# A change to a kernel

A Trainium2 kernel in raw Bass. Each change is traced through the code before it is run; then its result is given, and at the end why.

## The inputs

From the reference program:

~~~python
kernel_name = 'mk_gnn_resnorm_d1_gnn_r64_16dd03'
_drawn_inputs = setup_inputs
def setup_inputs(seed: int=0):
    np.random.seed(seed)
    _w = jnp.asarray
    def _rec_inputs():
        import jax
        import jax.numpy as jnp
        _gk = jax.random.key(seed)
        x = -0.0001006 + 1 * jax.random.normal(jax.random.fold_in(_gk, 1), (100000, 96), jnp.float32)
        src = jax.random.randint(jax.random.fold_in(_gk, 2), (25000,), 0, 100000, jnp.int32)
        dst = jax.random.randint(jax.random.fold_in(_gk, 3), (25000,), 0, 100000, jnp.int32)
        _o = jnp.argsort(dst, stable=True)
        src = src[_o]
        dst = dst[_o]
        edge_attr_32 = 0.000196303 + 1.00016 * jax.random.normal(jax.random.fold_in(_gk, 11), (25000, 32), jnp.float32)
        return (x, src, dst, edge_attr_32)
    x, src, dst, edge_attr_32 = _rec_inputs()
    def _L0_gnn_setup():
        import jax, jax.numpy as jnp
        import numpy as np
        N, E = (50000, 12500)
        DIN = DOUT = 96
        DE = 32
        def _egnn_conv(x, src, dst, edge_attr, W_msg, W_edge, W_root, b):
            msg = x[src] @ W_msg + edge_attr @ W_edge
            agg = jax.ops.segment_max(msg, dst, num_segments=x.shape[0])
            agg = jnp.where(jnp.isneginf(agg), 0.0, agg)
            return agg + x @ W_root + b
        key = jax.random.key(seed)
        ks = jax.random.split(key, 10)
        rn = lambda k, sh, sc: jax.random.normal(k, sh, jnp.float32) * sc
        return {'X': rn(ks[0], (N, DIN), 1.0), 'edge_index': jax.random.randint(ks[1], (2, E), 0, N, jnp.int32), 'edge_attr': rn(ks[2], (E, DE), 1.0), 'W1_msg': rn(ks[3], (DIN, DOUT), DIN ** (-0.5)), 'W1_edge': rn(ks[4], (DE, DOUT), DE ** (-0.5)), 'W1_root': rn(ks[5], (DIN, DOUT), DIN ** (-0.5)), 'b1': jnp.zeros((DOUT,), jnp.float32), 'W2_msg': rn(ks[6], (DOUT, DOUT), DOUT ** (-0.5)), 'W2_edge': rn(ks[7], (DE, DOUT), DE ** (-0.5)), 'W2_root': rn(ks[8], (DOUT, DOUT), DOUT ** (-0.5)), 'b2': jnp.zeros((DOUT,), jnp.float32)}
    _L0_gnn_all = _L0_gnn_setup()
    _L0_gnn_in = {k: v for k, v in _L0_gnn_all.items() if k in ('W1_msg', 'W1_edge', 'W1_root', 'b1', 'W2_msg', 'W2_edge', 'W2_root', 'b2')}
    del _L0_gnn_all
    return {'x': x, 'src': src, 'dst': dst, 'edge_attr_32': edge_attr_32, 'L0_gnn_W1_msg': _L0_gnn_in['W1_msg'], 'L0_gnn_W1_edge': _L0_gnn_in['W1_edge'], 'L0_gnn_W1_root': _L0_gnn_in['W1_root'], 'L0_gnn_b1': _L0_gnn_in['b1'], 'L0_gnn_W2_msg': _L0_gnn_in['W2_msg'], 'L0_gnn_W2_edge': _L0_gnn_in['W2_edge'], 'L0_gnn_W2_root': _L0_gnn_in['W2_root'], 'L0_gnn_b2': _L0_gnn_in['b2']}
def setup_inputs(seed=0):
    import zlib
    import numpy as np
    out = dict(_drawn_inputs(seed))
    spreads = {'L0_gnn_b1': (0.0, 0.1), 'L0_gnn_b2': (0.0, 0.1)}
    factors = {}
    for name, (base, spread) in spreads.items():
        noise = np.random.default_rng([zlib.crc32(name.encode()), seed]).standard_normal(out[name].shape)
        drawn = base * np.exp(spread * noise) if base else spread * noise
        out[name] = jnp.asarray(drawn.astype(out[name].dtype))
    for name, factor in factors.items():
        out[name] = (out[name] * factor).astype(out[name].dtype)
    return out
~~~

## The kernel

This version passes the check below. Parts that the changes do not touch are left out, as marked.

~~~python
import concourse.bass as bass
from concourse import mybir
from contextlib import ExitStack
P = 128
N, D = 100000, 96
E, DE = 25000, 32
TPC = 4
CH = TPC * P
NCH = -(-E // CH)
EP = NCH * CH
NT = NCH * TPC
NB = -(-N // CH)
LAG = 3
TAIL_P = (N - (NB - 1) * CH) // TPC
R = 4
STORE_LAG = R + 3
FAR = 1 << 20
FMAX = 3.4028234663852886e38
EPS = 1e-5
SLOPE = 0.01
ZCOL = 1500
NZ = N * D // (P * ZCOL)
assert N * D % (P * ZCOL) == 0 and NZ == NCH + 1 and NB == 4 * NCH and NCH % R == 1
class Step:
    def __init__(self, q, a, b):
        self.q, self.a, self.b = q, a, b
    @property
    def at(self):
        return self.q * self.a + self.b
    def before(self, k):
        return Step(self.q, self.a, self.b - k)
    def slot(self, n):
        assert self.a % n == 0
        return self.b % n
    def turn(self, n):
        assert self.a % n == 0
        return self.q * (self.a // n) + self.b // n
    def reached(self, k):
        return self.a * (self.q if isinstance(self.q, int) else 1) + self.b >= k
def each_chunk(eng, step, after_first=None):
    for s in range(R):
        step(0, s)
    if after_first:
        after_first()
    with eng.Fori(1, NCH // R) as q:
        for s in range(R):
            step(q, s)
    step(NCH // R, 0, last=True)
def chunk(q, s):
    return Step(q, R, s)
def block_a(q, s, t):
    return Step(q, 2 * R, 2 * s + t)
def block_s(q, s, t):
    return Step(q, 2 * R, 2 * NCH + 2 * s + t)
LAST_CHUNK = Step(NCH // R, R, 0)
LAST_BLOCK = Step(0, R, NB - 1)
def gnn_kernel(nc, x, xt, src, dst, dst_next, dst_row, dst_prev, eat,
               w1m, w1e, w1r, b1, w2m, w2e, w2r, b2, out):
    f32 = mybir.dt.float32
    i32 = mybir.dt.int32
    ALU = mybir.AluOpType
    ACT = mybir.ActivationFunctionType
    ds = bass.ds
    table = nc.dram_tensor("agg1_table", (N, D), f32, kind="Internal").ap()
    mask_row = nc.dram_tensor("mask_row", (P, NT), f32, kind="Internal").ap()
    root_keep = nc.dram_tensor("root_keep", (NCH, D, CH), f32, kind="Internal").ap()
    c1d_keep = nc.dram_tensor("c1d_keep", (NCH, D, CH), f32, kind="Internal").ap()
    xd_keep = nc.dram_tensor("xd_keep", (NCH, P, TPC * D), f32, kind="Internal").ap()
# ... lines 69 to 73 left out
    with ctx:
        def sb(name, shape, dt=f32):
            return ctx.enter_context(nc.sbuf_tensor(name, shape, dt))
        def pb(name, shape):
            return ctx.enter_context(nc.psum_tensor(name, shape, f32))
        def sem(name):
            return ctx.enter_context(nc.semaphore(name))
        def sems(name, n):
            return [sem(f"{name}{i}") for i in range(n)]
# ... lines 83 to 85 left out
        wr1 = sb("wr1", [D + 1, D])
        wr2 = sb("wr2", [D + 1, D])
# ... lines 88 to 106 left out
        rt1 = sb("rt1", [D, R, CH])
        mx2 = sb("mx2", [D, 2, CH])
        xd = sb("xd", [D, 2, CH])
        c1d = sb("c1d", [D, R, CH])
        yd = sb("yd", [D, 2, CH])
        yn = sb("yn", [P, 2, TPC * D])
        nat = sb("nat", [P, NT * D])
        stage = sb("stage", [P, 2, TPC * D])
        xtb = sb("xtb", [D + 1, R, CH])
        c1t = sb("c1t", [D + 1, 2, CH])
        c2t = sb("c2t", [D, 2, CH])
        ob = sb("ob", [P, R, TPC * D])
        stat = sb("stat", [P, 4, TPC, 6])
        mv = sb("mv", [P, 4, TPC, 2])
# ... lines 121 to 128 left out
        ps_1 = pb("ps_1", [P, CH])
        ps_2 = pb("ps_2", [P, CH])
        ps_y = [pb(f"ps_y{k}", [P, CH]) for k in range(2)]
        s_const = sem("s_const")
        s_index = sem("s_index")
        s_ident0 = sem("s_ident0")
        s_ident = sem("s_ident")
        s_zero = sem("s_zero")
        s_epsc = sem("s_epsc")
        s_ones = sem("s_ones")
        s_prep = sem("s_prep")
        s_mask_w = sem("s_mask_w")
        s_cleared = sem("s_cleared")
        l_src = sems("l_src", R)
        l_dst = sems("l_dst", R)
        l_ea = sems("l_ea", R)
        l_mask = sems("l_mask", R)
        l_xt = sems("l_xt", R)
        l_rt = sems("l_rt", R)
        l_c1d = sems("l_c1d", R)
        l_xd = sems("l_xd", R)
        k_rt = sems("k_rt", R)
        k_c1d = sems("k_c1d", R)
# ... lines 152 to 159 left out
        a_scan = sem("a_scan")
        a_r = sem("a_r")
        a_rc = sem("a_rc")
# ... lines 163 to 169 left out
        a_c1 = sem("a_c1")
# ... lines 171 to 181 left out
        d_1 = sem("d_1")
        d_e1 = sem("d_e1")
        d_c1 = sem("d_c1")
        d_2 = sem("d_2")
        d_e2 = sem("d_e2")
        d_c2 = sem("d_c2")
        d_y = sem("d_y")
        d_n = sem("d_n")
        ln = [dict(stats=sem(f"ln_stats{k}"), mv=sem(f"ln_mv{k}"), std=sem(f"ln_std{k}"),
                   rstd=sem(f"ln_rstd{k}"), shift=sem(f"ln_shift{k}"), done=sem(f"ln_done{k}")) for k in "de"]
        DENSE, EDGE = 0, 1
        block = ctx.enter_context(nc.Block())
        def cols(j):
            return slice(j * P, (j + 1) * P)
        def row(j):
            return slice(j * D, (j + 1) * D)
# ... lines 198 to 204 left out
            def gather(rows, where, which, c, e, landed):
                for r in range(TPC):
                    nc.gpsimd.indirect_dma_start(
                        out=where[:, e.slot(R), row(r)], out_offset=None, in_=rows,
                        in_offset=bass.IndirectOffsetOnAxis(ap=now_gat[:, c.slot(R), which, r:r + 1], axis=0),
                    ).then_inc(landed[e.slot(R)], 16)
            def scatter(rows, e):
                for r in range(TPC):
                    nc.gpsimd.indirect_dma_start(
                        out=rows,
                        out_offset=bass.IndirectOffsetOnAxis(ap=now_end[:, e.slot(R), r:r + 1], axis=0),
                        in_=stage[:, e.slot(2), row(r)], in_offset=None, bounds_check=N - 1,
                        oob_is_err=False).then_inc(sc[e.slot(2)], 16)
            pool.wait_ge(s_index, 5 * 16)
            pool.wait_ge(s_prep, 6)
            def stage_gather(c):
                nc.gpsimd.tensor_copy(now_gat[:, c.slot(R), :, :], gat_i[:, :, ds(c.at * TPC, TPC)])\
                  .then_inc(s_now, 1)
            def stage_end(c, e):
                nc.gpsimd.tensor_copy(now_end[:, e.slot(R), :], end_i[:, ds(c.at * TPC, TPC)])\
                  .then_inc(s_end, 1)
# ... lines 226 to 287 left out
        def _(sp):
# ... lines 289 to 299 left out
            sp.dma_start(mask_row, row_m[:, :]).then_inc(s_mask_w, 16)
            sp.wait_ge(s_mask_w, 16)
            def load_block(d):
                if d.reached(R):
                    sp.wait_ge(d_y, d.before(R - 1).at)
                sp.dma_start(xtb[0:D, d.slot(R), :], xt[ds(d.at, 1), :, :].rearrange("o d e -> d (o e)"))\
                  .then_inc(l_xt[d.slot(R)], 16)
            def store_block(d):
                if d.reached(0):
                    sp.wait_ge(ln[DENSE]["done"], d.at + 1)
                    sp.dma_start(out_b[ds(d.at, 1), :, :].rearrange("o p f -> p (o f)"),
                                 ob[:, d.slot(R), :]).then_inc(o_st[d.slot(R)], 16)
            def load_edges(c, e, used, scanned):
                k = e.slot(R)
                if c.reached(R):
                    sp.wait_ge(used, c.before(R - 1).at)
                    sp.wait_ge(scanned, c.before(R - 1).at)
                sp.dma_start(xe[D:P, k, :], eat[ds(c.at, 1), :, :].rearrange("o d e -> d (o e)"))\
                  .then_inc(l_ea[k], 16)
                sp.dma_start(mask[:, k, :],
                             mask_c[ds(c.at, 1), :, :].rearrange("c o e -> (c o) e").to_broadcast([D, CH]))\
                  .then_inc(l_mask[k], 16)
            def keep(where, c, what, ready, kept):
                if c.reached(0):
                    k = c.slot(R)
                    sp.wait_ge(ready, c.at + 1)
                    sp.dma_start(where[ds(c.at, 1), :, :].rearrange("o d e -> d (o e)"), what[:, k, :])\
                      .then_inc(kept[k], 16)
            def back(where, c, what, read, landed):
                k = c.slot(R)
                if c.reached(R):
                    sp.wait_ge(read, c.before(R - 1).at)
                sp.dma_start(what[:, k, :], where[ds(c.at, 1), :, :].rearrange("o d e -> d (o e)"))\
                  .then_inc(landed[k], 16)
            def keep_own(c):
                if c.reached(0):
                    k = c.slot(R)
                    sp.wait_ge(l_dst[k], 64 * c.turn(R) + 64)
                    sp.dma_start(xd_keep[ds(c.at, 1), :, :].rearrange("o d e -> d (o e)"), g_dst[:, k, :])\
                      .then_inc(k_xd[k], 16)
            def step_a(q, s, last=False):
                c, d0, d1 = chunk(q, s), block_a(q, s, 0), block_a(q, s, 1)
                load_edges(c, c, a_r, a_scan)
                load_block(d0)
                store_block(d0.before(STORE_LAG))
                keep_own(c.before(R - 1))
                keep(root_keep, c.before(R), rt1, a_rc, k_rt)
                load_block(d1)
                store_block(d1.before(STORE_LAG))
                keep(c1d_keep, c.before(R), c1d, a_c1, k_c1d)
            each_chunk(sp, step_a)
            def keep_last():
                for i in range(R - 1, -1, -1):
                    if i < R - 1:
                        keep_own(LAST_CHUNK.before(i))
                    keep(root_keep, LAST_CHUNK.before(i), rt1, a_rc, k_rt)
                    keep(c1d_keep, LAST_CHUNK.before(i), c1d, a_c1, k_c1d)
            def step_s(q, s, last=False):
                for t in range(2):
                    d = block_s(q, s, t)
                    load_block(d)
                    store_block(d.before(STORE_LAG))
            each_chunk(sp, step_s, after_first=keep_last)
            for k in range(R):
                for kept in (k_rt, k_c1d, k_xd):
                    sp.wait_ge(kept[k], 16 * ((NCH + R - 1 - k) // R))
            sp.wait_ge(a_r, NCH)
            sp.wait_ge(a_own, NCH)
            def step_b(q, s, last=False):
                c = chunk(q, s)
                back(root_keep, c, rt1, b_c1, l_rt)
                back(c1d_keep, c, c1d, b_r, l_c1d)
                load_edges(c, Step(q, R, NCH + s), b_m, b_scan)
                back(xd_keep, c, g_dst, e_y, l_xd)
            def store_last():
                for i in range(STORE_LAG - 1, 0, -1):
                    store_block(LAST_BLOCK.before(i))
                sp.wait_ge(ln[DENSE]["done"], NB)
                sp.dma_start(out_tail, ob[0:TAIL_P, LAST_BLOCK.slot(R), :])\
                  .then_inc(o_st[LAST_BLOCK.slot(R)], 16)
# ... lines 380 to 383 left out
        def _(pe):
# ... lines 385 to 387 left out
            def forward(ps, rows, done):
                for r in range(TPC):
                    last = nc.tensor.transpose(ps[0:D, cols(r)], rows[:, row(r)], ident[:, :])
                last.then_inc(done, 1)
            def back(ps, t, done):
                for r in range(TPC):
                    last = nc.tensor.transpose(ps[:, row(r)], t[:, cols(r)], ident[0:D, 0:D])
                last.then_inc(done, 1)
            def product(ps, w, t, done):
                nc.tensor.matmul(ps[0:D, :], w, t, start=True, stop=True).then_inc(done, 1)
            def dense_1(d):
                pe.wait_ge(l_xt[d.slot(R)], 16 * d.turn(R) + 16)
                if d.reached(1):
                    pe.wait_ge(d_e1, d.at)
                product(ps_1, wr1[:, :], xtb[:, d.slot(R), :], d_1)
            def dense_2(d):
                pe.wait_ge(d_c1, d.at + 1)
                if d.reached(1):
                    pe.wait_ge(d_e2, d.at)
                product(ps_2, wr2[:, :], c1t[:, d.slot(2), :], d_2)
            def dense_2b(d):
                if d.reached(0):
                    dense_2(d)
            def dense_back(d):
                if d.reached(0):
                    pe.wait_ge(d_y, d.at + 1)
                    if d.reached(2):
                        pe.wait_ge(ln[DENSE]["done"], d.before(1).at)
                    back(ps_y[d.slot(2)], c2t[:, d.slot(2), :], d_n)
            def maxima_back(c):
                if c.reached(0):
                    pe.wait_ge(a_scan, c.at + 1)
                    if c.reached(1):
                        pe.wait_ge(a_nc, c.at)
                    back(ps_n, mx1[:, c.slot(2), :], a_n)
            def step_a(q, s, last=False):
                c, d0, d1 = chunk(q, s), block_a(q, s, 0), block_a(q, s, 1)
                k, u = c.slot(R), c.slot(2)
                pe.wait_ge(l_src[k], 64 * c.turn(R) + 64)
                if c.reached(1):
                    pe.wait_ge(a_xd, c.at)
                forward(ps_t, g_src[:, k, :], a_t)
                dense_1(d0)
                dense_2b(d0.before(1))
                pe.wait_ge(l_dst[k], 64 * c.turn(R) + 64)
                pe.wait_ge(a_xe, c.at + 1)
                forward(ps_t, g_dst[:, k, :], a_own)
                maxima_back(c.before(1))
                dense_back(d0.before(2))
                pe.wait_ge(l_ea[k], 16 * c.turn(R) + 16)
                if c.reached(1):
                    pe.wait_ge(a_scan, c.at)
                product(ps_m, wm1[:, :], xe[:, k, :], a_m)
                if c.reached(1):
                    pe.wait_ge(a_z1, c.at)
                product(ps_r, wr1[0:D, :], xe[0:D, k, :], a_r)
                dense_1(d1)
                dense_2(d0)
                pe.wait_ge(a_xd, c.at + 1)
                pe.wait_ge(a_rc, c.at + 1)
                product(ps_r, wr1[0:D, :], xd[:, u, :], a_r1)
                dense_back(d1.before(2))
            each_chunk(pe, step_a)
            def step_s(q, s, last=False):
                for t in range(2):
                    d = block_s(q, s, t)
                    dense_1(d)
                    dense_2(d.before(1))
                    dense_back(d.before(2))
            maxima_back(LAST_CHUNK)
            each_chunk(pe, step_s)
            dense_2(LAST_BLOCK)
            dense_back(LAST_BLOCK.before(1))
            dense_back(LAST_BLOCK)
            pe.wait_ge(a_xd, NCH)
            pe.wait_ge(a_z1, NCH)
            pe.wait_ge(a_nc, NCH)
            def sums_back(c):
                if c.reached(0):
                    pe.wait_ge(b_z2, c.at + 1)
                    if c.reached(1):
                        pe.wait_ge(b_nc, c.at)
                    back(ps_n, yd[:, c.slot(2), :], b_n)
            def step_b(q, s, last=False):
# ... lines 472 to 482 left out
                pe.wait_ge(b_c1, c.at + 1)
                pe.wait_ge(l_ea[e.slot(R)], 16 * e.turn(R) + 16)
                if c.reached(1):
                    pe.wait_ge(b_scan, c.at)
                product(ps_m, wm2[:, :], xe[:, e.slot(R), :], b_m)
            each_chunk(pe, step_b)
            sums_back(LAST_CHUNK)
        @block.scalar
        def _(act):
            act.wait_ge(s_zero, 1)
            act.wait_ge(s_epsc, 1)
            def clear(i):
                act.dma_start(table_z[ds(i, 1), :, :].rearrange("o p c -> p (o c)"), zero[:, :])\
                   .then_inc(s_cleared, 16)
            def copy(to, of, done):
                nc.scalar.activation(to, of, ACT.Copy).then_inc(done, 1)
            def norm_std(kind, i):
                k = 2 * kind + i.slot(2)
                act.wait_ge(ln[kind]["mv"], i.at + 1)
                if i.reached(2):
                    act.wait_ge(ln[kind]["rstd"], i.before(1).at)
                nc.scalar.activation(std[:, k, :], mv[:, k, :, 1], ACT.Sqrt,
                                     bias=epsc[:, :]).then_inc(ln[kind]["std"], 1)
            def dense_e1(d):
                act.wait_ge(d_1, d.at + 1)
                if d.reached(2):
                    act.wait_ge(d_2, d.before(1).at)
                copy(c1t[0:D, d.slot(2), :], ps_1[0:D, :], d_e1)
            def dense_e2(d):
                if not d.reached(0):
                    return
                act.wait_ge(d_2, d.at + 1)
                if d.reached(2):
                    act.wait_ge(d_n, d.before(1).at)
                copy(c2t[:, d.slot(2), :], ps_2[0:D, :], d_e2)
            def dense_std(d):
                if d.reached(0):
                    norm_std(DENSE, d)
            def dense_norm(d):
                if d.reached(0):
                    k = d.slot(2)
                    act.wait_ge(ln[DENSE]["shift"], d.at + 1)
                    if d.reached(R):
                        act.wait_ge(o_st[d.slot(R)], 16 * d.turn(R))
                    for r in range(TPC):
                        last = nc.scalar.activation(
                            ob[:, d.slot(R), row(r)], ps_y[k][:, row(r)], ACT.Identity,
                            bias=shift[:, k, r:r + 1], scale=rstd[:, k, r:r + 1])
                    last.then_inc(ln[DENSE]["done"], 1)
            def maxima(c):
                if c.reached(0):
                    act.wait_ge(a_n, c.at + 1)
                    copy(nat[:, ds(c.at * TPC * D, TPC * D)], ps_n[:, 0:TPC * D], a_nc)
            def step_a(q, s, last=False):
                c, d0, d1 = chunk(q, s), block_a(q, s, 0), block_a(q, s, 1)
                k, u = c.slot(R), c.slot(2)
                act.wait_ge(a_t, c.at + 1)
                if c.reached(R):
                    act.wait_ge(a_r, c.before(R - 1).at)
                copy(xe[0:D, k, :], ps_t[0:D, :], a_xe)
                clear(c.at)
                dense_e1(d0)
                dense_e2(d0.before(1))
                act.wait_ge(a_own, c.at + 1)
                if c.reached(2):
                    act.wait_ge(a_r1, c.before(1).at)
                copy(xd[:, u, :], ps_t[0:D, :], a_xd)
                maxima(c.before(1))
                dense_norm(d0.before(3))
                dense_std(d0.before(2))
                act.wait_ge(a_r, c.at + 1)
                if c.reached(R):
                    act.wait_ge(k_rt[k], 16 * c.turn(R))
                copy(rt1[:, k, :], ps_r[0:D, :], a_rc)
                dense_e1(d1)
                dense_e2(d0)
                dense_norm(d1.before(3))
                dense_std(d1.before(2))
            clear(NZ - 1)
            each_chunk(act, step_a)
            maxima(LAST_CHUNK)
            def step_s(q, s, last=False):
                c = chunk(q, s)
                act.wait_ge(a_nc, c.at + 1)
                if c.reached(2):
                    act.wait_ge(sc[c.slot(2)], 64 * c.turn(2))
                copy(stage[:, c.slot(2), :], nat[:, ds(c.at * TPC * D, TPC * D)], s_stage)
                for t in range(2):
                    d = block_s(q, s, t)
                    dense_e1(d)
                    dense_e2(d.before(1))
                    dense_norm(d.before(3))
                    dense_std(d.before(2))
            each_chunk(act, step_s)
            dense_e2(LAST_BLOCK)
            dense_norm(LAST_BLOCK.before(2))
            dense_std(LAST_BLOCK.before(1))
            dense_norm(LAST_BLOCK.before(1))
            dense_std(LAST_BLOCK)
            dense_norm(LAST_BLOCK)
            def sums(c):
                if c.reached(0):
                    act.wait_ge(b_n, c.at + 1)
                    if c.reached(2):
                        act.wait_ge(ln[EDGE]["done"], c.before(1).at)
                    copy(yn[:, c.slot(2), :], ps_n[:, 0:TPC * D], b_nc)
                    norm_std(EDGE, c)
            each_chunk(act, lambda q, s, last=False: sums(chunk(q, s).before(1)))
            sums(LAST_CHUNK)
            act.wait_ge(s_cleared, 16 * NZ)
        @block.vector
        def _(dve):
            V = nc.vector
# ... lines 596 to 609 left out
            dve.wait_ge(s_const, 10 * 16)
            def leaky(to, of, done):
                V.scalar_tensor_tensor(out=to, in0=of, scalar=SLOPE, in1=of,
                                       op0=ALU.mult, op1=ALU.max).then_inc(done, 1)
            def scan(c, mx, mk, done):
                if c.reached(1):
                    dve.wait_ge(done, c.at)
                    first = mx[:, c.before(1).slot(2), CH - 1:CH]
                else:
                    first = 0.0
                V.tensor_tensor_scan(mx[:, c.slot(2), :], mask[:, mk, :], ps_m[0:D, :], first,
                                     ALU.min, ALU.max).then_inc(done, 1)
            def dense_c1(d):
                dve.wait_ge(d_e1, d.at + 1)
                leaky(c1t[0:D, d.slot(2), :], c1t[0:D, d.slot(2), :], d_c1)
            def dense_c2(d):
                if not d.reached(0):
                    return
                dve.wait_ge(d_e2, d.at + 1)
                leaky(c2t[:, d.slot(2), :], c2t[:, d.slot(2), :], d_c2)
            def dense_x(d):
                if not d.reached(0):
                    return
                dve.wait_ge(d_c2, d.at + 1)
                dve.wait_ge(l_xt[d.slot(R)], 16 * d.turn(R) + 16)
                t = c2t[:, d.slot(2), :]
                V.tensor_tensor(t, t, xtb[0:D, d.slot(R), :], ALU.add).then_inc(d_y, 1)
            def norm_stats(kind, i, rows):
                k = 2 * kind + i.slot(2)
                sm = ln[kind]
                if i.reached(2):
                    dve.wait_ge(sm["mv"], i.before(1).at)
                for r in range(TPC):
                    last = V.bn_stats(stat[:, k, r, :], rows(r))
                last.then_inc(sm["stats"], 1)
            def norm_aggr(kind, i):
                if not i.reached(0):
                    return
                k = 2 * kind + i.slot(2)
                sm = ln[kind]
                dve.wait_ge(sm["stats"], i.at + 1)
                if i.reached(2):
                    dve.wait_ge(sm["done"], i.before(1).at)
                V.memset(idle[:, :], 0.0)
                for r in range(TPC):
                    last = V.bn_aggr(mv[:, k, r, :], stat[:, k, r, :])
                last.then_inc(sm["mv"], 1)
            def norm_rstd(kind, i):
                k = 2 * kind + i.slot(2)
                sm = ln[kind]
                dve.wait_ge(sm["std"], i.at + 1)
                if i.reached(2):
                    dve.wait_ge(sm["done"], i.before(1).at)
                V.reciprocal(rstd[:, k, :], std[:, k, :]).then_inc(sm["rstd"], 1)
            def dense_stats(d):
                if d.reached(0):
                    dve.wait_ge(d_n, d.at + 1)
                    norm_stats(DENSE, d, lambda r: ps_y[d.slot(2)][:, row(r)])
            def dense_rstd(d):
                if d.reached(0):
                    norm_rstd(DENSE, d)
            def dense_shift(d):
                if d.reached(0):
                    k = d.slot(2)
                    dve.wait_ge(ln[DENSE]["rstd"], d.at + 1)
                    V.scalar_tensor_tensor(out=shift[:, k, :], in0=mv[:, k, :, 0], scalar=-1.0,
                                           in1=rstd[:, k, :], op0=ALU.mult, op1=ALU.mult)\
                     .then_inc(ln[DENSE]["shift"], 1)
            def step_a(q, s, last=False):
                c, d0, d1 = chunk(q, s), block_a(q, s, 0), block_a(q, s, 1)
                k, u = c.slot(R), c.slot(2)
                dense_rstd(d0.before(3))
                dense_c1(d0)
                dense_shift(d0.before(3))
                dense_c2(d0.before(1))
                dense_stats(d0.before(2))
                dense_x(d0.before(1))
                norm_aggr(DENSE, d0.before(2))
                dve.wait_ge(a_m, c.at + 1)
                dve.wait_ge(l_mask[k], 16 * c.turn(R) + 16)
                if c.reached(2):
                    dve.wait_ge(a_n, c.before(1).at)
                    dve.wait_ge(a_z1, c.before(1).at)
                scan(c, mx1, k, a_scan)
                dense_rstd(d1.before(3))
                dense_c1(d1)
                dense_shift(d1.before(3))
                dense_c2(d0)
                dense_stats(d1.before(2))
                dense_x(d0)
                dve.wait_ge(a_r1, c.at + 1)
                dve.wait_ge(a_scan, c.at + 1)
                if c.reached(R):
                    dve.wait_ge(k_c1d[k], 16 * c.turn(R))
                V.scalar_tensor_tensor(out=c1d[:, k, :], in0=ps_r[0:D, :], scalar=b1c[:, 0:1],
                                       in1=mx1[:, u, :], op0=ALU.add, op1=ALU.add).then_inc(a_z1, 1)
                norm_aggr(DENSE, d1.before(2))
                dve.wait_ge(a_z1, c.at + 1)
                leaky(c1d[:, k, :], c1d[:, k, :], a_c1)
            each_chunk(dve, step_a)
            def step_s(q, s, last=False):
                for t in range(2):
                    d = block_s(q, s, t)
                    dense_rstd(d.before(3))
                    dense_c1(d)
                    dense_shift(d.before(3))
                    dense_c2(d.before(1))
                    dense_stats(d.before(2))
                    dense_x(d.before(1))
                    norm_aggr(DENSE, d.before(2))
            each_chunk(dve, step_s)
            dense_rstd(LAST_BLOCK.before(2))
            dense_c2(LAST_BLOCK)
            dense_shift(LAST_BLOCK.before(2))
            dense_stats(LAST_BLOCK.before(1))
            dense_x(LAST_BLOCK)
            norm_aggr(DENSE, LAST_BLOCK.before(1))
            dense_stats(LAST_BLOCK)
            dense_rstd(LAST_BLOCK.before(1))
            dense_shift(LAST_BLOCK.before(1))
            norm_aggr(DENSE, LAST_BLOCK)
            dense_rstd(LAST_BLOCK)
            dense_shift(LAST_BLOCK)
            def edge_rstd(c):
                if c.reached(0):
                    norm_rstd(EDGE, c)
            def edge_norm(c):
                if c.reached(0):
                    e = Step(c.q, c.a, NCH + c.b)
                    dve.wait_ge(ln[EDGE]["rstd"], c.at + 1)
                    dve.wait_ge(sc[e.slot(2)], 64 * e.turn(2))
                    for r in range(TPC):
                        last = V.tensor_scalar(stage[:, e.slot(2), row(r)], yn[:, c.slot(2), row(r)],
                                               mv[:, 2 + c.slot(2), r, 0:1], rstd[:, 2 + c.slot(2), r:r + 1],
                                               ALU.subtract, ALU.mult)
                    last.then_inc(ln[EDGE]["done"], 1)
            def edge_c2(c):
                if c.reached(0):
                    dve.wait_ge(b_nc, c.at + 1)
                    leaky(yn[:, c.slot(2), :], yn[:, c.slot(2), :], e_c2)
            def edge_x(c):
                if c.reached(0):
                    dve.wait_ge(e_c2, c.at + 1)
                    dve.wait_ge(l_xd[c.slot(R)], 16 * c.turn(R) + 16)
                    t = yn[:, c.slot(2), :]
                    V.tensor_tensor(t, t, g_dst[:, c.slot(R), :], ALU.add).then_inc(e_y, 1)
            def edge_stats(c):
                if c.reached(0):
                    dve.wait_ge(e_y, c.at + 1)
                    norm_stats(EDGE, c, lambda r: yn[:, c.slot(2), row(r)])
            def step_b(q, s, last=False):
# ... lines 761 to 774 left out
                dve.wait_ge(b_m, c.at + 1)
                dve.wait_ge(l_mask[e.slot(R)], 16 * e.turn(R) + 16)
                if c.reached(2):
                    dve.wait_ge(b_z2, c.before(1).at)
# ... lines 779 to 783 left out
                    dve.wait_ge(b_n, c.before(1).at)
                V.scalar_tensor_tensor(out=yd[:, u, :], in0=ps_r[0:D, :], scalar=b2c[:, 0:1],
                                       in1=mx2[:, u, :], op0=ALU.add, op1=ALU.add).then_inc(b_z2, 1)
                norm_aggr(EDGE, c.before(1))
            each_chunk(dve, step_b)
            edge_rstd(LAST_CHUNK.before(1))
            edge_norm(LAST_CHUNK.before(1))
# ... lines 791 to 796 left out
def kernel(x, src, dst, edge_attr_32, L0_gnn_W1_msg, L0_gnn_W1_edge, L0_gnn_W1_root, L0_gnn_b1,
# ... lines 798 to 807 left out
    xt = np.zeros((NB * CH, D), np.float32)
    xt[:N] = x
    xt = xt.reshape(NB, P, TPC, D).transpose(0, 3, 2, 1).reshape(NB, D, CH)
# ... lines 811 to 821 left out
    for name, a in arrays.items():
        a = np.ascontiguousarray(a)
        feed[f"in_{name}"] = a
        args[name] = nc.dram_tensor(f"in_{name}", a.shape, mybir.dt.from_np(a.dtype), kind="ExternalInput").ap()
    out = nc.dram_tensor("out_0", (N, D), mybir.dt.float32, kind="ExternalOutput").ap()
# ... lines 827 to 829 left out
~~~

## The check

Each version is built for the chip and then run in the instruction-level simulator with its race detector on. The run must end, and the outputs must be finite and agree with the reference within bounds. A version can fail by a data race, a semaphore race, a deadlock, NaN or inf, wrong values, a read of memory that it has not written, or a refusal by the build. The simulator fills memory that was never written with NaN and refuses most reads of bytes that still belong to an earlier tile. The race detector takes semaphore waits and drains, with what follows from them, as order. Queue order serves between TensorE's matmuls and transposes, except in the row-tile case below; on another engine it does not order a compute instruction's write after an earlier compute instruction's read, whatever the distance. It also counts as data races, when nothing orders them, two engines on one PSUM bank and 32-partition quadrant, reads included; two matmuls from different row tiles of one tiling mode into one bank and quadrant; and two Pool instructions in which different Q7 cores both read or both write the same 16 partitions, the cores being counted from each operand's start partition. A wait on an engine's compute instruction covers its earlier compute instructions. Most reads of SBUF or PSUM bytes last written under another tensor's name are refused, padding included.

## Change 1, to the kernel above

~~~diff
--- before.py
+++ after.py
@@ -13,7 +13,8 @@
 LAG = 3
 TAIL_P = (N - (NB - 1) * CH) // TPC
 R = 4
-STORE_LAG = R + 3
+XR = 2 * R
+STORE_LAG = XR + 4
 FAR = 1 << 20
 FMAX = 3.4028234663852886e38
 EPS = 1e-5
@@ -35,6 +36,8 @@
     def turn(self, n):
         assert self.a % n == 0
         return self.q * (self.a // n) + self.b // n
+    def is_block(self):
+        return self.reached(0) and not (isinstance(self.q, int) and self.at >= NB)
     def reached(self, k):
         return self.a * (self.q if isinstance(self.q, int) else 1) + self.b >= k
 def each_chunk(eng, step, after_first=None):
@@ -53,7 +56,8 @@
 def block_s(q, s, t):
     return Step(q, 2 * R, 2 * NCH + 2 * s + t)
 LAST_CHUNK = Step(NCH // R, R, 0)
-LAST_BLOCK = Step(0, R, NB - 1)
+LAST_BLOCK = Step(0, XR, NB - 1)
+DRAIN = [LAST_BLOCK.before(-k) for k in range(1, 7)]
 def gnn_kernel(nc, x, xt, src, dst, dst_next, dst_row, dst_prev, eat,
                w1m, w1e, w1r, b1, w2m, w2e, w2r, b2, out):
     f32 = mybir.dt.float32
@@ -112,9 +116,9 @@
         yn = sb("yn", [P, 2, TPC * D])
         nat = sb("nat", [P, NT * D])
         stage = sb("stage", [P, 2, TPC * D])
-        xtb = sb("xtb", [D + 1, R, CH])
-        c1t = sb("c1t", [D + 1, 2, CH])
-        c2t = sb("c2t", [D, 2, CH])
+        xtb = sb("xtb", [D + 1, XR, CH])
+        c1t = sb("c1t", [D + 1, R, CH])
+        c2t = sb("c2t", [D, R, CH])
         ob = sb("ob", [P, R, TPC * D])
         stat = sb("stat", [P, 4, TPC, 6])
         mv = sb("mv", [P, 4, TPC, 2])
@@ -133,8 +137,8 @@
         s_index = sem("s_index")
         s_ident0 = sem("s_ident0")
         s_ident = sem("s_ident")
+        s_epsc = sem("s_epsc")
         s_zero = sem("s_zero")
-        s_epsc = sem("s_epsc")
         s_ones = sem("s_ones")
         s_prep = sem("s_prep")
         s_mask_w = sem("s_mask_w")
@@ -143,7 +147,7 @@
         l_dst = sems("l_dst", R)
         l_ea = sems("l_ea", R)
         l_mask = sems("l_mask", R)
-        l_xt = sems("l_xt", R)
+        l_xt = sems("l_xt", XR)
         l_rt = sems("l_rt", R)
         l_c1d = sems("l_c1d", R)
         l_xd = sems("l_xd", R)
@@ -300,10 +304,10 @@
             sp.dma_start(mask_row, row_m[:, :]).then_inc(s_mask_w, 16)
             sp.wait_ge(s_mask_w, 16)
             def load_block(d):
-                if d.reached(R):
-                    sp.wait_ge(d_y, d.before(R - 1).at)
-                sp.dma_start(xtb[0:D, d.slot(R), :], xt[ds(d.at, 1), :, :].rearrange("o d e -> d (o e)"))\
-                  .then_inc(l_xt[d.slot(R)], 16)
+                if d.reached(XR):
+                    sp.wait_ge(d_y, d.before(XR - 1).at)
+                sp.dma_start(xtb[0:D, d.slot(XR), :], xt[ds(d.at, 1), :, :].rearrange("o d e -> d (o e)"))\
+                  .then_inc(l_xt[d.slot(XR)], 16)
             def store_block(d):
                 if d.reached(0):
                     sp.wait_ge(ln[DENSE]["done"], d.at + 1)
@@ -396,24 +400,29 @@
             def product(ps, w, t, done):
                 nc.tensor.matmul(ps[0:D, :], w, t, start=True, stop=True).then_inc(done, 1)
             def dense_1(d):
-                pe.wait_ge(l_xt[d.slot(R)], 16 * d.turn(R) + 16)
+                if not d.is_block():
+                    return
+                pe.wait_ge(l_xt[d.slot(XR)], 16 * d.turn(XR) + 16)
                 if d.reached(1):
                     pe.wait_ge(d_e1, d.at)
-                product(ps_1, wr1[:, :], xtb[:, d.slot(R), :], d_1)
+                product(ps_1, wr1[:, :], xtb[:, d.slot(XR), :], d_1)
             def dense_2(d):
+                if not d.is_block():
+                    return
                 pe.wait_ge(d_c1, d.at + 1)
                 if d.reached(1):
                     pe.wait_ge(d_e2, d.at)
-                product(ps_2, wr2[:, :], c1t[:, d.slot(2), :], d_2)
-            def dense_2b(d):
-                if d.reached(0):
-                    dense_2(d)
+                product(ps_2, wr2[:, :], c1t[:, d.slot(R), :], d_2)
             def dense_back(d):
-                if d.reached(0):
+                if d.is_block():
                     pe.wait_ge(d_y, d.at + 1)
                     if d.reached(2):
                         pe.wait_ge(ln[DENSE]["done"], d.before(1).at)
-                    back(ps_y[d.slot(2)], c2t[:, d.slot(2), :], d_n)
+                    back(ps_y[d.slot(2)], c2t[:, d.slot(R), :], d_n)
+            def dense(d):
+                dense_1(d)
+                dense_2(d.before(2))
+                dense_back(d.before(4))
             def maxima_back(c):
                 if c.reached(0):
                     pe.wait_ge(a_scan, c.at + 1)
@@ -428,12 +437,12 @@
                     pe.wait_ge(a_xd, c.at)
                 forward(ps_t, g_src[:, k, :], a_t)
                 dense_1(d0)
-                dense_2b(d0.before(1))
+                dense_2(d0.before(2))
                 pe.wait_ge(l_dst[k], 64 * c.turn(R) + 64)
                 pe.wait_ge(a_xe, c.at + 1)
                 forward(ps_t, g_dst[:, k, :], a_own)
                 maxima_back(c.before(1))
-                dense_back(d0.before(2))
+                dense_back(d0.before(4))
                 pe.wait_ge(l_ea[k], 16 * c.turn(R) + 16)
                 if c.reached(1):
                     pe.wait_ge(a_scan, c.at)
@@ -442,23 +451,19 @@
                     pe.wait_ge(a_z1, c.at)
                 product(ps_r, wr1[0:D, :], xe[0:D, k, :], a_r)
                 dense_1(d1)
-                dense_2(d0)
+                dense_2(d1.before(2))
                 pe.wait_ge(a_xd, c.at + 1)
                 pe.wait_ge(a_rc, c.at + 1)
                 product(ps_r, wr1[0:D, :], xd[:, u, :], a_r1)
-                dense_back(d1.before(2))
+                dense_back(d1.before(4))
             each_chunk(pe, step_a)
             def step_s(q, s, last=False):
                 for t in range(2):
-                    d = block_s(q, s, t)
-                    dense_1(d)
-                    dense_2(d.before(1))
-                    dense_back(d.before(2))
+                    dense(block_s(q, s, t))
             maxima_back(LAST_CHUNK)
             each_chunk(pe, step_s)
-            dense_2(LAST_BLOCK)
-            dense_back(LAST_BLOCK.before(1))
-            dense_back(LAST_BLOCK)
+            for d in DRAIN:
+                dense(d)
             pe.wait_ge(a_xd, NCH)
             pe.wait_ge(a_z1, NCH)
             pe.wait_ge(a_nc, NCH)
@@ -489,8 +494,8 @@
             sums_back(LAST_CHUNK)
         @block.scalar
         def _(act):
+            act.wait_ge(s_epsc, 1)
             act.wait_ge(s_zero, 1)
-            act.wait_ge(s_epsc, 1)
             def clear(i):
                 act.dma_start(table_z[ds(i, 1), :, :].rearrange("o p c -> p (o c)"), zero[:, :])\
                    .then_inc(s_cleared, 16)
@@ -503,23 +508,25 @@
                     act.wait_ge(ln[kind]["rstd"], i.before(1).at)
                 nc.scalar.activation(std[:, k, :], mv[:, k, :, 1], ACT.Sqrt,
                                      bias=epsc[:, :]).then_inc(ln[kind]["std"], 1)
+            def dense_std(d):
+                if d.is_block():
+                    norm_std(DENSE, d)
             def dense_e1(d):
+                if not d.is_block():
+                    return
                 act.wait_ge(d_1, d.at + 1)
-                if d.reached(2):
-                    act.wait_ge(d_2, d.before(1).at)
-                copy(c1t[0:D, d.slot(2), :], ps_1[0:D, :], d_e1)
+                if d.reached(R):
+                    act.wait_ge(d_2, d.before(R - 1).at)
+                copy(c1t[0:D, d.slot(R), :], ps_1[0:D, :], d_e1)
             def dense_e2(d):
-                if not d.reached(0):
+                if not d.is_block():
                     return
                 act.wait_ge(d_2, d.at + 1)
-                if d.reached(2):
-                    act.wait_ge(d_n, d.before(1).at)
-                copy(c2t[:, d.slot(2), :], ps_2[0:D, :], d_e2)
-            def dense_std(d):
-                if d.reached(0):
-                    norm_std(DENSE, d)
+                if d.reached(R):
+                    act.wait_ge(d_n, d.before(R - 1).at)
+                copy(c2t[:, d.slot(R), :], ps_2[0:D, :], d_e2)
             def dense_norm(d):
-                if d.reached(0):
+                if d.is_block():
                     k = d.slot(2)
                     act.wait_ge(ln[DENSE]["shift"], d.at + 1)
                     if d.reached(R):
@@ -529,6 +536,11 @@
                             ob[:, d.slot(R), row(r)], ps_y[k][:, row(r)], ACT.Identity,
                             bias=shift[:, k, r:r + 1], scale=rstd[:, k, r:r + 1])
                     last.then_inc(ln[DENSE]["done"], 1)
+            def dense(d):
+                dense_norm(d.before(6))
+                dense_std(d.before(5))
+                dense_e1(d)
+                dense_e2(d.before(2))
             def maxima(c):
                 if c.reached(0):
                     act.wait_ge(a_n, c.at + 1)
@@ -536,28 +548,28 @@
             def step_a(q, s, last=False):
                 c, d0, d1 = chunk(q, s), block_a(q, s, 0), block_a(q, s, 1)
                 k, u = c.slot(R), c.slot(2)
+                dense_norm(d0.before(6))
+                dense_std(d0.before(5))
                 act.wait_ge(a_t, c.at + 1)
                 if c.reached(R):
                     act.wait_ge(a_r, c.before(R - 1).at)
                 copy(xe[0:D, k, :], ps_t[0:D, :], a_xe)
                 clear(c.at)
                 dense_e1(d0)
-                dense_e2(d0.before(1))
+                dense_e2(d0.before(2))
                 act.wait_ge(a_own, c.at + 1)
                 if c.reached(2):
                     act.wait_ge(a_r1, c.before(1).at)
                 copy(xd[:, u, :], ps_t[0:D, :], a_xd)
                 maxima(c.before(1))
-                dense_norm(d0.before(3))
-                dense_std(d0.before(2))
+                dense_norm(d1.before(6))
+                dense_std(d1.before(5))
                 act.wait_ge(a_r, c.at + 1)
                 if c.reached(R):
                     act.wait_ge(k_rt[k], 16 * c.turn(R))
                 copy(rt1[:, k, :], ps_r[0:D, :], a_rc)
                 dense_e1(d1)
-                dense_e2(d0)
-                dense_norm(d1.before(3))
-                dense_std(d1.before(2))
+                dense_e2(d1.before(2))
             clear(NZ - 1)
             each_chunk(act, step_a)
             maxima(LAST_CHUNK)
@@ -568,18 +580,10 @@
                     act.wait_ge(sc[c.slot(2)], 64 * c.turn(2))
                 copy(stage[:, c.slot(2), :], nat[:, ds(c.at * TPC * D, TPC * D)], s_stage)
                 for t in range(2):
-                    d = block_s(q, s, t)
-                    dense_e1(d)
-                    dense_e2(d.before(1))
-                    dense_norm(d.before(3))
-                    dense_std(d.before(2))
+                    dense(block_s(q, s, t))
             each_chunk(act, step_s)
-            dense_e2(LAST_BLOCK)
-            dense_norm(LAST_BLOCK.before(2))
-            dense_std(LAST_BLOCK.before(1))
-            dense_norm(LAST_BLOCK.before(1))
-            dense_std(LAST_BLOCK)
-            dense_norm(LAST_BLOCK)
+            for d in DRAIN:
+                dense(d)
             def sums(c):
                 if c.reached(0):
                     act.wait_ge(b_n, c.at + 1)
@@ -620,20 +624,22 @@
                 V.tensor_tensor_scan(mx[:, c.slot(2), :], mask[:, mk, :], ps_m[0:D, :], first,
                                      ALU.min, ALU.max).then_inc(done, 1)
             def dense_c1(d):
+                if not d.is_block():
+                    return
                 dve.wait_ge(d_e1, d.at + 1)
-                leaky(c1t[0:D, d.slot(2), :], c1t[0:D, d.slot(2), :], d_c1)
+                leaky(c1t[0:D, d.slot(R), :], c1t[0:D, d.slot(R), :], d_c1)
             def dense_c2(d):
-                if not d.reached(0):
+                if not d.is_block():
                     return
                 dve.wait_ge(d_e2, d.at + 1)
-                leaky(c2t[:, d.slot(2), :], c2t[:, d.slot(2), :], d_c2)
+                leaky(c2t[:, d.slot(R), :], c2t[:, d.slot(R), :], d_c2)
             def dense_x(d):
-                if not d.reached(0):
+                if not d.is_block():
                     return
                 dve.wait_ge(d_c2, d.at + 1)
-                dve.wait_ge(l_xt[d.slot(R)], 16 * d.turn(R) + 16)
-                t = c2t[:, d.slot(2), :]
-                V.tensor_tensor(t, t, xtb[0:D, d.slot(R), :], ALU.add).then_inc(d_y, 1)
+                dve.wait_ge(l_xt[d.slot(XR)], 16 * d.turn(XR) + 16)
+                t = c2t[:, d.slot(R), :]
+                V.tensor_tensor(t, t, xtb[0:D, d.slot(XR), :], ALU.add).then_inc(d_y, 1)
             def norm_stats(kind, i, rows):
                 k = 2 * kind + i.slot(2)
                 sm = ln[kind]
@@ -643,8 +649,6 @@
                     last = V.bn_stats(stat[:, k, r, :], rows(r))
                 last.then_inc(sm["stats"], 1)
             def norm_aggr(kind, i):
-                if not i.reached(0):
-                    return
                 k = 2 * kind + i.slot(2)
                 sm = ln[kind]
                 dve.wait_ge(sm["stats"], i.at + 1)
@@ -662,74 +666,64 @@
                     dve.wait_ge(sm["done"], i.before(1).at)
                 V.reciprocal(rstd[:, k, :], std[:, k, :]).then_inc(sm["rstd"], 1)
             def dense_stats(d):
-                if d.reached(0):
+                if d.is_block():
                     dve.wait_ge(d_n, d.at + 1)
                     norm_stats(DENSE, d, lambda r: ps_y[d.slot(2)][:, row(r)])
+            def dense_aggr(d):
+                if d.is_block():
+                    norm_aggr(DENSE, d)
             def dense_rstd(d):
-                if d.reached(0):
+                if d.is_block():
                     norm_rstd(DENSE, d)
             def dense_shift(d):
-                if d.reached(0):
+                if d.is_block():
                     k = d.slot(2)
                     dve.wait_ge(ln[DENSE]["rstd"], d.at + 1)
                     V.scalar_tensor_tensor(out=shift[:, k, :], in0=mv[:, k, :, 0], scalar=-1.0,
                                            in1=rstd[:, k, :], op0=ALU.mult, op1=ALU.mult)\
                      .then_inc(ln[DENSE]["shift"], 1)
+            def dense_head(d):
+                dense_c1(d.before(1))
+                dense_c2(d.before(3))
+                dense_rstd(d.before(5))
+            def dense_tail(d):
+                dense_x(d.before(3))
+                dense_shift(d.before(5))
+                dense_stats(d.before(4))
+                dense_aggr(d.before(4))
             def step_a(q, s, last=False):
                 c, d0, d1 = chunk(q, s), block_a(q, s, 0), block_a(q, s, 1)
                 k, u = c.slot(R), c.slot(2)
-                dense_rstd(d0.before(3))
-                dense_c1(d0)
-                dense_shift(d0.before(3))
-                dense_c2(d0.before(1))
-                dense_stats(d0.before(2))
-                dense_x(d0.before(1))
-                norm_aggr(DENSE, d0.before(2))
+                dense_head(d0)
+                dense_tail(d0)
                 dve.wait_ge(a_m, c.at + 1)
                 dve.wait_ge(l_mask[k], 16 * c.turn(R) + 16)
                 if c.reached(2):
                     dve.wait_ge(a_n, c.before(1).at)
                     dve.wait_ge(a_z1, c.before(1).at)
                 scan(c, mx1, k, a_scan)
-                dense_rstd(d1.before(3))
-                dense_c1(d1)
-                dense_shift(d1.before(3))
-                dense_c2(d0)
-                dense_stats(d1.before(2))
-                dense_x(d0)
+                dense_head(d1)
                 dve.wait_ge(a_r1, c.at + 1)
                 dve.wait_ge(a_scan, c.at + 1)
                 if c.reached(R):
                     dve.wait_ge(k_c1d[k], 16 * c.turn(R))
                 V.scalar_tensor_tensor(out=c1d[:, k, :], in0=ps_r[0:D, :], scalar=b1c[:, 0:1],
                                        in1=mx1[:, u, :], op0=ALU.add, op1=ALU.add).then_inc(a_z1, 1)
-                norm_aggr(DENSE, d1.before(2))
+                dense_tail(d1)
                 dve.wait_ge(a_z1, c.at + 1)
                 leaky(c1d[:, k, :], c1d[:, k, :], a_c1)
             each_chunk(dve, step_a)
             def step_s(q, s, last=False):
                 for t in range(2):
-                    d = block_s(q, s, t)
-                    dense_rstd(d.before(3))
-                    dense_c1(d)
-                    dense_shift(d.before(3))
-                    dense_c2(d.before(1))
-                    dense_stats(d.before(2))
-                    dense_x(d.before(1))
-                    norm_aggr(DENSE, d.before(2))
+                    dense_head(block_s(q, s, t))
+                    dense_tail(block_s(q, s, t))
             each_chunk(dve, step_s)
-            dense_rstd(LAST_BLOCK.before(2))
-            dense_c2(LAST_BLOCK)
-            dense_shift(LAST_BLOCK.before(2))
-            dense_stats(LAST_BLOCK.before(1))
-            dense_x(LAST_BLOCK)
-            norm_aggr(DENSE, LAST_BLOCK.before(1))
-            dense_stats(LAST_BLOCK)
-            dense_rstd(LAST_BLOCK.before(1))
-            dense_shift(LAST_BLOCK.before(1))
-            norm_aggr(DENSE, LAST_BLOCK)
-            dense_rstd(LAST_BLOCK)
-            dense_shift(LAST_BLOCK)
+            for d in DRAIN:
+                dense_head(d)
+                dense_tail(d)
+            def edge_aggr(c):
+                if c.reached(0):
+                    norm_aggr(EDGE, c)
             def edge_rstd(c):
                 if c.reached(0):
                     norm_rstd(EDGE, c)
@@ -784,7 +778,7 @@
                     dve.wait_ge(b_n, c.before(1).at)
                 V.scalar_tensor_tensor(out=yd[:, u, :], in0=ps_r[0:D, :], scalar=b2c[:, 0:1],
                                        in1=mx2[:, u, :], op0=ALU.add, op1=ALU.add).then_inc(b_z2, 1)
-                norm_aggr(EDGE, c.before(1))
+                edge_aggr(c.before(1))
             each_chunk(dve, step_b)
             edge_rstd(LAST_CHUNK.before(1))
             edge_norm(LAST_CHUNK.before(1))
~~~

### Trace

1. The diff in order.
- Constants: `XR = 2 * R` = 8; `STORE_LAG = XR + 4` = 12, was 7.
- `Step.is_block` is new. `LAST_BLOCK` has a = 8, b = 195. `DRAIN` is blocks 196..201.
- SBUF: `xtb` 4 to 8 slots, `c1t` and `c2t` 2 to 4 slots. `l_xt` has 8 semaphores. `s_epsc` and `s_zero` swap places.
- SP: `load_block` uses slot(XR) and waits `d_y` at lag 7. `store_block` is unchanged, called at lag 12.
- PE: `dense_1(d)`, `dense_2(d-2)`, `dense_back(d-4)`, on `ps_1`, `ps_2`, `ps_y`.
- ACT: e1 at d, e2 at d-2, std at d-5, norm at d-6. Waits on `d_2` and `d_n` are at lag R-1. `dense_norm` keeps its `o_st` wait.
- DVE: c1 d-1, c2 d-3, x d-3, stats and aggr d-4, rstd and shift d-5. `norm_aggr` loses its guard; `dense_aggr` and `edge_aggr` carry it.

2. Numbering. NCH = 49, NB = 196. `each_chunk` runs q = 0 in Python, `Fori(1, 12)` with one traced body, then q = 12. Blocks in phase A are 8q+2s+t, 0..97; in phase S, 98+8q+2s+t, ending at 194 and 195. With a = 8, `slot(8)` is b % 8 and `turn(8)` is q + b//8. For block 98, slot 2 and turn 12 give a wait of 208, which is 13 loads on `l_xt[2]` (2, 10, .., 98). Counting holds, negative b included.

3. Does `is_block` cut the tail correctly? DRAIN has q = 0, so 196 is skipped by `dense_1`, `dense_2` gets 194, and `dense_norm` reaches 195 at 201. At q = 12 in phase S, at = 195 at most. Each stage meets every block once: closed by the at >= NB test.

4. Are the deeper rings guarded? `xtb`: load of d waits `d_y` >= d-7, so x of block d-8 has read the slot, and that x follows `dense_1(d-8)` through d_1, d_e1, d_c1, d_2, d_e2, d_c2. `c1t`: e1 of d waits `d_2` >= d-3, the product of block d-4. `c2t`: e2 waits `d_n` >= d-3, the transpose of d-4. In the loop body the smallest cases are 8 >= 4 for e1 and 8-2 = 6 >= 4 for e2, so both waits are emitted. `ps_1` and `ps_2` remain guarded by `d_e1` and `d_e2`.

5. What does `reached` decide in the loop body? It returns `self.a * (self.q if isinstance(self.q, int) else 1) + self.b >= k`. For a loop register it tests the q = 1 trip, and that answer serves trips 1..11. So a lag is sound only where q = 1 already satisfies the condition. Each lag therefore needs a test at q = 1, s = 0:
- `dense_back(d0-4)`: 4 >= 2, emitted.
- `norm_std` on d0-5: 3 >= 2, emitted; `norm_rstd` the same.
- stats and aggr at d0-4: 4 >= 2, emitted.
- `dense_norm(d0-6)`: 2 >= 0, so it runs, but `if d.reached(R)` is 2 >= 4, false.
- `store_block(d0-12)`: 8-12 = -4 >= 0, false.
The old lags gave 5 >= 4 for norm and 1 >= 0 for store, so both were emitted before.

6. The stores by hand. `store_block` is entirely under `if d.reached(0)`. In the phase A body: s = 0 gives -4 and -3, s = 1 gives -2 and -1, all skipped; s = 2 gives 0 and 1, s = 3 gives 2 and 3, emitted. Trip q = 1 stores 0, 1, 2, 3. Trip q = 2 should store 4..7 at s = 0, 1, but the body holds no such instructions; it stores 8..11 at s = 2, 3. Blocks 4..7, 12..15 and so on have no store. No other printed line stores these blocks in phase A.

7. Who counts these stores? `dense_norm` waits `o_st[d.slot(R)]` >= 16 * d.turn(R). By trip:
- q = 1, s = 0: blocks 2 and 3, no wait needed.
- q = 1, s = 1: blocks 4 and 5, b = -4 and -3, reached(4) holds; turn 2-1 = 1, wait for 16 on slots 0 and 1. SP stores blocks 0 and 1 in chunk 6, after `load_block(12)` and `load_block(13)`, which need `d_y` >= 5 and 6. The x of block 4 is at DVE d = 7, that of block 5 at d = 8, both reachable while ACT stands in chunk 5. Satisfied.
- q = 1, s = 2: blocks 6 and 7 want 16 on slots 2 and 3, from blocks 2 and 3 stored in chunk 7. `load_block(14)` and `load_block(15)` need `d_y` >= 7 and 8, done at d = 9 and 10. Satisfied.
- q = 1, s = 3 (chunk 7): block 8, b = 0, turn 2, waits `o_st[0]` >= 32.

8. Can `o_st[0]` reach 32? Block 0 gave 16. Block 4, the next block of slot 0, is never stored. The next store on this slot is block 8, at q = 2, s = 2, behind `sp.wait_ge(ln[DENSE]["done"], 9)`. The ninth `done` increment is block 8's own norm, the instruction behind the ACT wait. That is a cycle: ACT waits for a store of block 8, SP waits for the norm of block 8. `o_st` counts only block stores in the printed lines, and phase A's next contributor is this one.

9. The missing wait from step 5: block 10 (q = 2, s = 0) would write `ob` slot 2 with no `o_st` wait while the DMA of block 6 should read it. That would be a candidate race, but it lies after block 8 in ACT's program. Before the stall the unguarded norms are only blocks 0..3, whose slots have no earlier reader.

10. Does anything fail before chunk 7? DVE `dense_tail(d)` needs `d_n` of d-4, which PE issues at d after `done` >= d-5; ACT supplies that norm at the head of d from the shift at DVE d-1. No cycle there. `ACT.Identity` on `ps_y` and the DVE operands keep their former forms. SBUF grows by 16 KiB per partition (8 + 4 + 4). The printed large buffers come to about 149,000 bytes; the total cannot be formed with lines left out, and their names suggest no overflow. The set-up of `xtb`'s and `c1t`'s ones row is left out and is not judged.

11. Weighing. The cycle of step 8 is met on every schedule, at block 8 in chunk 7. The unguarded `ob` write and the unwritten output rows are later and are not reached. The forecast is that the run stops with ACT waiting on `o_st[0]` for 32 and SP unable to supply it.

Verdict before the run: it deadlocks (chance of passing: 2 in 100).

### Result

The version deadlocked.

~~~text
DeadlockException: Deadlock detected!
simulate(): machine quiescent with 17 timeline(s) still parked — deadlock:
  Core 0: ACT waits for SP, SP waits for DVE, DVE waits for ACT.
  The program has branches, so an instruction said to be still to come may never run.
  Core 0: ACT is stuck at I-2949 (Activation, kernel.py:535): o_st0 (Sem158) is 16 and must be >= 32. SP I-1171 (DMACopy, kernel.py:314) adds 16 on each pass of its loop, and SP is stuck in that loop at I-5166; 8 more instructions would add to i
~~~

## Trying a fix

Step 8 found it: ACT's I-2949 wants `o_st0` at 32, block 8's norm, while SP's I-1171 has given 16, from block 0; the message is cut there. A repair must emit every body store (`STORE_LAG` at most 8); the one below also emits step 9's missing `o_st` wait.

~~~diff
--- before.py
+++ after.py
@@ -15,5 +15,5 @@
 R = 4
 XR = 2 * R
-STORE_LAG = XR + 4
+STORE_LAG = XR
 FAR = 1 << 20
 FMAX = 3.4028234663852886e38
@@ -530,5 +530,5 @@
                     k = d.slot(2)
                     act.wait_ge(ln[DENSE]["shift"], d.at + 1)
-                    if d.reached(R):
+                    if d.reached(R) or not isinstance(d.q, int):
                         act.wait_ge(o_st[d.slot(R)], 16 * d.turn(R))
                     for r in range(TPC):
~~~

At q = 1 the first store tests 8 - 8 >= 0, so all eight are emitted. Blocks 2 and 3 wait for 0, block 10 for 32, after blocks 2 and 6. SP's store of d-8 needs ACT only at d-2, whose loads are issued, and ACT's norm of b needs the store of b-4, issued at b+4. The ring depths stay. Left are a register wait for zero and faults that the stall hid in later chunks or in left-out lines; both look unlikely. Chance of passing: 87 in 100.

The patched version passed the check.

The run confirms that the patched version passes; it was not run on a chip. It cures the fault: the body now holds all eight stores, and the norm of block 10 has its `o_st` wait. The two hunks ran only together, so neither is proven alone. Given up are four blocks of store lag, 12 to 8. "`STORE_LAG` at most 8" holds only while guards are tested at q = 1; a second trip traced in Python in `each_chunk`, with `reached` tested at 2, would keep 12 (16 - 12 = 4).

## Why change 1 failed

The deciding rule comes from the code: for a loop register `reached` is answered once, at build time, at q = 1, and a guard that is false there removes its instruction from trips 1 to 11. Before the change both guards held at that trip, 8 - 7 = 1 >= 0 for the store and 5 >= 4 for the norm's wait. By the code a chip would hang too (not run), since the increments are absent from the program.

SP likely stops before it reaches block 8's own store, in `load_block(19)`: `d_y` must reach 12 but is 11, because DVE waits at `dense_rstd` of block 9 for a std queued behind ACT's stuck norm.

The trace in hindsight. The forecast was right, and steps 5 to 8 decided it. Step 8 errs on where SP stands: "SP waits for the norm of block 8". The message says SP waits for DVE, which waits for ACT; the likely place is in chunk 9, before the block 8 store of chunk 10. Step 9 errs in "while the DMA of block 6 should read it": block 6 has no store, and slot 2's last reader, block 2's store, was already awaited by block 6's norm. The `o_st` wait would still be missing from the body with only the stores restored; the patched version emits it. Step 10's space view rested partly on left-out lines; the run shows the build went through.

To carry over. When a change deepens a pipeline lag in a loop whose guards are decided once at build time for the first looped trip, evaluate every guard at that trip: a guard that is false there, through a negative index or one below its threshold, removes its instruction from every trip of the loop, and waits elsewhere may still count on it.
